# A change to a kernel

A Trainium2 kernel in raw Bass. Each change is traced through the code before it is run; then its result is given, and at the end why.

## The inputs

From the reference program:

~~~python
kernel_name = 'mk_adj_preln_d4_adj_256_8a90e8'
~~~

The reference program's inputs, by name, type and shape:

~~~text
x: float32 [2708, 256]
adj: float32 [2708, 2708]
L0_gnn_W: float32 [256, 256]
L0_gnn_a: float32 [512, 1]
L0_gnn_w_ih: float32 [768, 256]
L0_gnn_w_hh: float32 [768, 256]
L0_gnn_b_ih: float32 [768]
L0_gnn_b_hh: float32 [768]
L1_gnn_W: float32 [256, 256]
L2_gnn_W1: float32 [64, 256]
L2_gnn_W2: float32 [64, 64]
L2_gnn_W3: float32 [64, 256]
L2_gnn_U1: float32 [2, 256, 256]
L2_gnn_U2: float32 [2, 256, 256]
L2_gnn_ln_g: float32 [256]
L2_gnn_ln_b: float32 [256]
L3_gnn_W1: float32 [256, 32]
L3_gnn_W2: float32 [32, 256, 256]
L3_gnn_b: float32 [32, 256]
~~~

## The kernel

This version passes the check below. Parts that the changes do not touch are left out, as marked.

~~~python
import concourse.bass as bass
from concourse import mybir
from contextlib import ExitStack
F32 = mybir.dt.float32
F16 = mybir.dt.float16
BF16 = mybir.dt.bfloat16
F8 = mybir.dt.float8e4
I32 = mybir.dt.int32
ALU = mybir.AluOpType
ACT = mybir.ActivationFunctionType
AX = mybir.AxisListType
N, D = 2708, 256
T = -(-N // 128)
# ... lines 14 to 35 left out
def pipelined(eng, stages, count=T):
    deepest = max(lag for lag, _ in stages)
    first = deepest + deepest % 2 + 2
    pairs = (count - first) // 2
    def step(s):
        for lag, f in stages:
            if 0 <= s - lag < count:
                f(s - lag, (s - lag) % 2)
    for s in range(first):
        step(s)
    with eng.Fori(0, pairs, 1) as i:
        for u in range(2):
            for lag, f in stages:
                f(i * 2 + (first + u - lag), (first + u - lag) % 2)
    for s in range(first + 2 * pairs, count + deepest):
        step(s)
class Chain:
    def __init__(self, eng, sem, base=0):
        self.eng, self.sem, self.base, self.n = eng, sem, base, 0
    def __call__(self, instruction):
        self.n += 1
        instruction.then_inc(self.sem, 1)
        self.eng.wait_ge(self.sem, self.base + self.n)
class Steps:
    def __init__(self, eng, sem):
        self.eng, self.sem, self.n = eng, sem, 0
    def __call__(self, instruction):
        self.n += 1
        instruction.then_inc(self.sem, 1)
        return self.n
    def after(self, k=None):
        self.eng.wait_ge(self.sem, k or self.n)
def reuse(eng, sem, t, per=1, buffers=2):
    if not (isinstance(t, int) and t < buffers):
        eng.wait_ge(sem, t * per + (1 - buffers) * per)
def moved(eng, sem, t, k):
    eng.wait_ge(sem[k], t * 8 + (16 - 8 * k))
def reuse_moved(eng, sem, t, k):
    if not (isinstance(t, int) and t < 2):
        eng.wait_ge(sem[k], t * 8 - 8 * k)
def cols(a, t, width=D, off=0, n=None):
    return a[:, bass.ds(t * width + off, n or width)]
def hi(a, t, off=0, n=D):
    return cols(a, t, 2 * D, off, n)
def lo(a, t, off=0, n=D):
    return cols(a, t, 2 * D, D + off, n)
class Core:
    def __init__(self, nc, ctx):
        self.nc = nc
        sb = self.sb = lambda name, shape, dt=F32, c=ctx: c.enter_context(nc.sbuf_tensor(name, shape, dt))
        self.X = sb("X", [128, T * D])
        self.H = sb("H", [128, T * D])
        self.HL = sb("HL", [128, T * 2 * D], F16)
        self.idf = sb("idf", [128, 128])
        self.idh = sb("idh", [128, 128], F16)
        self.onesh = sb("onesh", [128, 1], F16)
        self.deg = sb("deg", [128, T])
        self.dinv = sb("dinv", [128, T])
        self.rdeg1 = sb("rdeg1", [128, T])
        self.bank = [ctx.enter_context(nc.psum_tensor(f"bank{b}", [128, BANK], F32)) for b in range(8)]
        self.fences = {e: ctx.enter_context(nc.semaphore(n)) for n, e in
                       (("act_fence", nc.scalar), ("pe_fence", nc.tensor), ("dve_fence", nc.vector),
                        ("pool_fence", nc.gpsimd))}
    def fence(self, eng):
        eng.sem_inc(self.fences[eng], 1)
def constants(core, x):
    nc = core.nc
    with nc.cleanup_on_exit(), ExitStack() as ctx:
        x_loaded = nc.alloc_semaphore("x_loaded")
        zeroed = nc.alloc_semaphore("zeroed")
        block = ctx.enter_context(nc.Block())
        @block.sync
        def _(sp):
            sp.dma_start(core.X[:].rearrange("p (t f) -> p t f", t=T),
                         x.rearrange("(t p) f -> p t f", p=128)).then_inc(x_loaded, 16)
            sp.wait_ge(x_loaded, 16)
        @block.gpsimd
        def _(pool):
            pool.memset(core.idf[:], 0.0).then_inc(zeroed, 1)
            pool.memset(core.idh[:], 0.0).then_inc(zeroed, 1)
            pool.memset(core.onesh[:], 1.0)
            pool.wait_ge(zeroed, 2)
            for m in (core.idf, core.idh):
                pool.affine_select(out=m[:], in_=m[:], compare_op=ALU.not_equal, fill=1.0, base=0,
                                   pattern=[[-1, 128]], channel_multiplier=1)
def rsqrt_vector(dve, root_ready, chain, v, r, root, a, b):
    dve.wait_ge(root_ready, 1)
    c = Chain(dve, chain)
    c(dve.reciprocal(a[:], root[:]))
    c(dve.tensor_tensor(b[:], a[:], a[:], ALU.mult))
    c(dve.tensor_tensor(b[:], b[:], v[:], ALU.mult))
    c(dve.tensor_scalar(b[:], b[:], -0.5, 1.5, ALU.mult, ALU.add))
    c(dve.tensor_tensor(r[:], a[:], b[:], ALU.mult))
def layernorm(core, name, src, relu=True, parts=False, scale_rows=None, affine=None, x_kept=None):
    nc, X, H, HL = core.nc, core.X, core.H, core.HL
    with nc.cleanup_on_exit(), ExitStack() as ctx:
        sem = {k: nc.alloc_semaphore(f"{name}_{k}")
# ... lines 133 to 139 stand in the diff
        if affine:
            gb = [sb(n, [128, D]) for n in ("g", "b")]
        block = ctx.enter_context(nc.Block())
        if affine:
            @block.sync
            def _(sp):
                for a, dram in zip(gb, affine):
                    sp.dma_start(a[:], dram.partition_broadcast(128)).then_inc(sem["affine_loaded"], 16)
                sp.dma_start(X[:].rearrange("p (t f) -> p t f", t=T),
                             x_kept.rearrange("(t p) f -> p t f", p=128)).then_inc(sem["affine_loaded"], 16)
# ... lines 150 to 164 stand in the diff
            dve.scalar_tensor_tensor(out=nmr[:], in0=m[:, 0, :], scalar=-1.0, in1=rstd[:],
                                     op0=ALU.mult, op1=ALU.mult).then_inc(sem["scales_ready"], 1)
            def split(t, k):
                reuse(dve, sem["lo_done"], t)
                dve.wait_ge(sem["rows_done"], t + 1)
                if scale_rows is None:
                    dve.tensor_scalar(u[k][:], cols(H, t), SH, None, ALU.mult).then_inc(sem["scaled"], 1)
                else:
                    dve.tensor_scalar(u[k][:], cols(H, t), cols(scale_rows, t, 1), SH,
                                      ALU.mult, ALU.mult).then_inc(sem["scaled"], 1)
            def low(t, k):
                dve.wait_ge(sem["hi_done"], t + 1)
                dve.tensor_tensor(lo(HL, t), u[k][:], hi(HL, t), ALU.subtract).then_inc(sem["lo_done"], 1)
            def scale_and_add(t, k):
                dve.wait_ge(sem["rows_done"], t + 1)
                c = Chain(dve, sem["affine_steps"], t * 2)
                c(dve.tensor_tensor(cols(H, t), cols(H, t), gb[0][:], ALU.mult))
                c(dve.tensor_tensor(cols(H, t), cols(H, t), gb[1][:], ALU.add))
                dve.tensor_tensor(cols(X, t), cols(X, t), cols(H, t), ALU.add)
            if affine:
                dve.wait_ge(sem["affine_loaded"], 48)
                pipelined(dve, [(0, scale_and_add)])
            if parts:
                pipelined(dve, [(0, split), (1, low)])
        @block.scalar
        def _(act):
            act.wait_ge(sem["var_ready"], 1)
            act.activation(root[:], ve[:], ACT.Sqrt).then_inc(sem["root_ready"], 1)
            act.wait_ge(sem["scales_ready"], 1)
            def rows(t, k):
                act.activation(cols(H, t), cols(src, t), ACT.Relu if relu else ACT.Identity,
                               bias=cols(nmr, t, 1), scale=cols(rstd, t, 1)).then_inc(sem["rows_done"], 1)
            def high(t, k):
                act.wait_ge(sem["scaled"], t + 1)
                core.fence(act)
                act.activation(hi(HL, t), u[k][:], ACT.Copy).then_inc(sem["hi_done"], 1)
            pipelined(act, [(0, rows), (1, high)] if parts else [(0, rows)])
def load_weight(sp, sem, dst, dram, rows=128):
    sp.dma_start(dst[:].rearrange("p (c n) -> p c n", n=dram.shape[1]),
                 dram.rearrange("(c p) n -> p c n", p=rows)).then_inc(sem, 16)
def transpose_parts(pe, ps, HL, t, idh):
    for c in range(2):
        pe.matmul(ps[:, c * 128:c * 128 + 128], hi(HL, t, c * 128, 128), idh[:], start=True, stop=False)
        last = pe.matmul(ps[:, c * 128:c * 128 + 128], lo(HL, t, c * 128, 128), idh[:],
                         start=False, stop=True)
    return last
def times_weight(pe, ps, xT, w, n=D, off=0, width=None, start=True, stop=True):
    width = width or n
    for c in range(2):
        last = pe.matmul(ps, xT[:, c * 128:c * 128 + 128], w[:, c * width + off:c * width + off + n],
                         start=start and c == 0, stop=stop and c == 1)
    return last
def attention_features(core, HLw, S, dB, dpB, dmin, W, a):
    nc, HL, idh = core.nc, core.HL, core.idh
    xt_bank, wh_bank = core.bank[0:2], core.bank[2:4]
    with nc.cleanup_on_exit(), ExitStack() as ctx:
        sem = lambda n: nc.alloc_semaphore(f"wh_{n}")
        loaded, xt_ready, xT_ready, wh_ready, hi_done, scores, scored, rep_ready, dB_done, tail, stored = (
            sem(n) for n in ("loaded", "xt_ready", "xT_ready", "wh_ready", "hi_done", "scores", "scored",
                             "rep_ready", "dB_done", "tail", "dB_ready"))
        sb = lambda n, s, d=F32: core.sb(f"wh_{n}", s, d, ctx)
        Wsb, aB = sb("W", [128, 2 * D]), sb("a", [128, 2 * D])
        xT = [sb(f"xT{k}", [128, D]) for k in range(2)]
        scr, sd = sb("scr", [128, 2 * D]), sb("sd", [128, 4])
        dcol, rep = sb("dcol", [128, T]), sb("rep", [128, NP])
        block = ctx.enter_context(nc.Block())
        @block.sync
        def _(sp):
            load_weight(sp, loaded, Wsb, W)
            sp.dma_start(aB[:], a.partition_broadcast(128)).then_inc(loaded, 16)
            sp.wait_ge(loaded, 32)
        @block.tensor
        def _(pe):
            pe.wait_ge(loaded, 32)
            def transposes(t, k):
                reuse(pe, xT_ready, t)
                transpose_parts(pe, xt_bank[k], HL, t, idh).then_inc(xt_ready, 1)
            def product(t, k):
                reuse(pe, scores, t, 2)
                pe.wait_ge(xT_ready, t + 1)
                times_weight(pe, wh_bank[k][:, 0:D], xT[k], Wsb).then_inc(wh_ready, 1)
            pipelined(pe, [(0, transposes), (1, product)])
# ... lines 247 to 255 left out
        def _(act):
# ... lines 257 to 260 left out
            def high(t, k):
                act.wait_ge(wh_ready, t + 1)
                core.fence(act)
                act.activation(hi(HLw, t), wh_bank[k][:, 0:D], ACT.Copy, scale=SH).then_inc(hi_done, 1)
            pipelined(act, [(0, evacuate), (1, high)])
# ... lines 266 to 270 left out
        def _(dve):
            dve.wait_ge(loaded, 32)
            def rest(t, k):
# ... lines 274 to 283 left out
                dve.tensor_copy(S[:, bass.ds(t, 1)], sd[:, 2 * k:2 * k + 1]).then_inc(scored, 1)
                dve.tensor_copy(dcol[:, bass.ds(t, 1)], sd[:, 2 * k + 1:2 * k + 2]).then_inc(scored, 1)
            pipelined(dve, [(0, rest)])
# ... lines 287 to 333 left out
def gat_gru(core, HLw, S, dpB, dmin, adj, adjT8, w_ih, w_hh, b_ih, b_hh):
    nc, X, H = core.nc, core.X, core.H
    p_bank, (a_bank, pv_bank, xt_bank, rz_bank, n_bank) = core.bank[0:3], core.bank[3:8]
    with nc.cleanup_on_exit(), ExitStack() as ctx:
        sem = lambda n: nc.alloc_semaphore(f"gat_{n}")
        sb = lambda n, s, d=F32: core.sb(f"gat_{n}", s, d, ctx)
        loaded, bias_sum, padded = sem("loaded"), sem("bias_sum"), sem("padded")
        adj_loaded, a8_stored = ([sem(f"{n}{k}") for k in range(2)] for n in ("adj_loaded", "a8_stored"))
        masked, small, exp_done, merged, p_ready, rs_ready = (
            sem(n) for n in ("masked", "small", "exp_done", "merged", "p_ready", "rs_ready"))
        pT_ready, hi_done, lo_done = sem("pT_ready"), sem("hi_done"), sem("lo_done")
        aT_ready, a8_done = sem("aT_ready"), sem("a8_done")
        pv_ready, hp_ready, xt_ready, xT_ready, gates_ready, gates_read = (
            sem(n) for n in ("pv_ready", "hp_ready", "xt_ready", "xT_ready", "gates_ready", "gates_read"))
        rz_done, reset_h, pre_n, n_done, gru_steps, updated = (
            sem(n) for n in ("rz_done", "reset_h", "pre_n", "n_done", "gru_steps", "updated"))
        wih, whh = sb("wih", [128, 6 * D]), sb("whh", [128, 6 * D])
        bi, bh = sb("bi", [128, 3 * D]), sb("bh", [128, 3 * D])
        A = [sb(f"A{k}", [128, NP]) for k in range(2)]
        P = [sb(f"P{k}", [128, NP]) for k in range(2)]
        E2 = sb("E2", [128, N])
        PhT = [core.HL[:, k * NP:(k + 1) * NP] for k in range(2)]
        PlT = [core.HL[:, (2 + k) * NP:(3 + k) * NP] for k in range(2)]
        a8 = [sb(f"a8{k}", [128, NP], F8) for k in range(2)]
        sm = sb("sm", [128, 16])
        rs = sb("rs", [128, 2])
        hp = [sb(f"hp{k}", [128, D]) for k in range(2)]
        hc = [sb(f"hc{k}", [128, D]) for k in range(2)]
        xT = [sb(f"xT{k}", [128, 2 * D]) for k in range(2)]
        rz = [sb(f"rz{k}", [128, 2 * D]) for k in range(2)]
        hn = [sb(f"hn{k}", [128, D]) for k in range(2)]
        inn = [sb(f"in{k}", [128, D]) for k in range(2)]
        sk = lambda k, j: sm[:, 8 * k + j:8 * k + j + 1]
        block = ctx.enter_context(nc.Block())
        @block.sync
        def _(sp):
            load_weight(sp, loaded, wih, w_ih)
            load_weight(sp, loaded, whh, w_hh)
            sp.dma_start(bi[:], b_ih.partition_broadcast(128)).then_inc(loaded, 16)
            sp.dma_start(bh[:], b_hh.partition_broadcast(128)).then_inc(loaded, 16)
            def load(t, k):
                reuse(sp, p_ready, t)
                reuse(sp, aT_ready, t, NCH)
                sp.dma_start(A[k][:], adj[bass.ds(t * 128, 128), :]).then_inc(adj_loaded[k], 16)
            def store(t, k):
                sp.wait_ge(a8_done, t * NCH + NCH)
                sp.dma_start(adjT8[bass.ds(t * 128, 128), :], a8[k][:].bitcast(F16)).then_inc(a8_stored[k], 16)
            pipelined(sp, [(0, load), (2, store)])
            for t in (T - 2, T - 1):
                moved(sp, a8_stored, t, t % 2)
        @block.gpsimd
        def _(pool):
            for k in range(2):
                pool.memset(P[k][:, N:NP], 0.0).then_inc(padded, 1)
        @block.vector
        def _(dve):
            dve.wait_ge(loaded, 64)
            dve.tensor_tensor(bi[:, 0:2 * D], bi[:, 0:2 * D], bh[:, 0:2 * D], ALU.add).then_inc(bias_sum, 1)
            dve.wait_ge(bias_sum, 1)
            def mask(t, k):
                reuse(dve, pT_ready, t, NCH)
                moved(dve, adj_loaded, t, k)
                c = Chain(dve, small, t * 7)
                core.fence(dve)
                c(dve.tensor_copy(sk(k, 0), S[:, bass.ds(t, 1)]))
                core.fence(dve)
                c(dve.tensor_tensor_reduce(out=P[k][:, 0:N], in0=A[k][:, 0:N], in1=dpB[:, 0:N], scale=1.0,
                                           scalar=0.0, op0=ALU.mult, op1=ALU.max, accum_out=sk(k, 1)))
                c(dve.tensor_tensor(sk(k, 2), sk(k, 0), dmin[:, 0:1], ALU.add))
                c(dve.tensor_tensor(sk(k, 3), sk(k, 2), sk(k, 1), ALU.add))
                c(dve.scalar_tensor_tensor(out=sk(k, 4), in0=sk(k, 3), scalar=SLOPE, in1=sk(k, 3),
                                           op0=ALU.mult, op1=ALU.max))
                c(dve.tensor_tensor(sk(k, 5), sk(k, 2), sk(k, 4), ALU.subtract))
                c(dve.scalar_tensor_tensor(out=sk(k, 6), in0=sk(k, 2), scalar=SLOPE, in1=sk(k, 4),
                                           op0=ALU.mult, op1=ALU.subtract))
            def probabilities(t, k):
                dve.wait_ge(exp_done, t * 2 + 2)
                dve.tensor_tensor(P[k][:, 0:N], P[k][:, 0:N], E2[:], ALU.max).then_inc(merged, 1)
                dve.wait_ge(merged, t + 1)
                dve.scalar_tensor_tensor(out=P[k][:, 0:N], in0=P[k][:, 0:N], scalar=1.0, in1=A[k][:, 0:N],
                                         op0=ALU.mult, op1=ALU.mult, accum_out=sk(k, 7)).then_inc(p_ready, 1)
            def lows(t, k):
# ... lines 416 to 428 stand in the diff
                dve.tensor_tensor(rz[k][:], rz_bank[:], bi[:, 0:2 * D], ALU.add).then_inc(gates_read, 1)
                dve.tensor_tensor(inn[k][:], n_bank[:, 0:D], bi[:, 2 * D:], ALU.add).then_inc(gates_read, 1)
                dve.tensor_tensor(hn[k][:], n_bank[:, D:], bh[:, 2 * D:], ALU.add).then_inc(gates_read, 1)
            def candidate(t, k):
                dve.wait_ge(rz_done, t + 1)
                dve.scalar_tensor_tensor(out=hn[k][:], in0=rz[k][:, 0:D], scalar=1.0, in1=hn[k][:],
                                         op0=ALU.add, op1=ALU.mult).then_inc(reset_h, 1)
                dve.wait_ge(reset_h, t + 1)
                dve.scalar_tensor_tensor(out=inn[k][:], in0=hn[k][:], scalar=0.5, in1=inn[k][:],
                                         op0=ALU.mult, op1=ALU.add).then_inc(pre_n, 1)
            def update(t, k):
                dve.wait_ge(n_done, t + 1)
                c = Chain(dve, gru_steps, t * 3)
                c(dve.tensor_tensor(hn[k][:], cols(H, t), inn[k][:], ALU.subtract))
                c(dve.scalar_tensor_tensor(out=hn[k][:], in0=rz[k][:, D:], scalar=1.0, in1=hn[k][:],
                                           op0=ALU.add, op1=ALU.mult))
# ... lines 445 to 452 stand in the diff
                reuse(act, merged, t, buffers=1)
                act.wait_ge(small, t * 7 + 7)
                act.activation(E2[:], P[k][:, 0:N], ACT.Exp, bias=sk(k, 6), scale=SLOPE).then_inc(exp_done, 1)
                act.activation(P[k][:, 0:N], P[k][:, 0:N], ACT.Exp, bias=sk(k, 5)).then_inc(exp_done, 1)
            def transposed(t, k):
                def adjacency(n, b, m):
                    act.wait_ge(aT_ready, t * NCH + n + 1)
                    core.fence(act)
                    act.activation(a8[k][:, b * 128:(b + m) * 128], a_bank[:, 0:m * 128], ACT.Copy,
                                   saturate=False).then_inc(a8_done, 1)
                reuse(act, pv_ready, t)
                reuse_moved(act, a8_stored, t, k)
                high_parts(act, p_bank, PhT[k], pT_ready, hi_done, t, adjacency)
            def features(t, k):
                reuse(act, gates_ready, t)
                act.wait_ge(xt_ready, t + 1)
                act.activation(xT[k][:], xt_bank[:], ACT.Copy).then_inc(xT_ready, 1)
            def sigmoids(t, k):
                act.wait_ge(gates_read, t * 3 + 3)
                act.activation(rz[k][:], rz[k][:], ACT.Tanh, scale=0.5).then_inc(rz_done, 1)
# ... lines 473 to 479 stand in the diff
            pe.wait_ge(loaded, 64)
            def transposes(t, k):
                def adjacency(n, b, m):
                    if not (isinstance(t, int) and t * NCH + n < 1):
                        pe.wait_ge(a8_done, t * NCH + n)
                    for j in range(m):
                        last = pe.transpose(a_bank[:, j * 128:j * 128 + 128],
                                            A[k][:, (b + j) * 128:(b + j) * 128 + 128], core.idf[:])
                    last.then_inc(aT_ready, 1)
                pe.wait_ge(p_ready, t + 1)
                transpose_rows(pe, p_bank, P[k], core.idf, lo_done, pT_ready, t, adjacency)
            def product(t, k):
                reuse(pe, hp_ready, t, 3, buffers=1)
                pe.wait_ge(lo_done, t * NCH + NCH)
                pe.wait_ge(a8_done, t * NCH + NCH)
                core.fence(pe)
                probabilities_times(pe, pv_bank[:, 0:D], PhT[k], PlT[k], HLw)
                for j in range(T):
                    last = pe.matmul(pv_bank[:, D:D + 1], a8[k][:, j * 128:j * 128 + 128], core.onesh[:],
                                     start=j == 0, stop=j == T - 1)
                last.then_inc(pv_ready, 1)
            def features(t, k):
                reuse(pe, xT_ready, t, buffers=1)
                pe.wait_ge(hp_ready, t * 3 + 3)
                for j, a in enumerate((hp[k], hp[k], hc[k], hc[k])):
                    last = pe.transpose(xt_bank[:, j * 128:j * 128 + 128],
                                        a[:, j % 2 * 128:j % 2 * 128 + 128], core.idf[:])
                last.then_inc(xt_ready, 1)
            def gates(t, k):
                reuse(pe, gates_read, t, 3, buffers=1)
                pe.wait_ge(xT_ready, t + 1)
                x_hp, x_h = xT[k][:, 0:D], xT[k][:, D:]
                times_weight(pe, rz_bank[:], x_hp, wih, 2 * D, 0, 3 * D, stop=False)
                times_weight(pe, rz_bank[:], x_h, whh, 2 * D, 0, 3 * D, start=False)
                times_weight(pe, n_bank[:, 0:D], x_hp, wih, D, 2 * D, 3 * D)
                times_weight(pe, n_bank[:, D:], x_h, whh, D, 2 * D, 3 * D).then_inc(gates_ready, 1)
            pipelined(pe, [(1, transposes), (3, features), (2, product), (3, gates)])
def degrees(core):
    nc, deg = core.nc, core.deg
    with nc.cleanup_on_exit(), ExitStack() as ctx:
        root_ready, newton, step = (nc.alloc_semaphore(f"deg_{n}") for n in ("root", "newton", "step"))
        root, a, b = (core.sb(f"deg_{n}_sb", [128, T], F32, ctx) for n in ("root", "a", "b"))
        block = ctx.enter_context(nc.Block())
        @block.scalar
        def _(act):
            act.activation(root[:], deg[:], ACT.Sqrt).then_inc(root_ready, 1)
        @block.vector
        def _(dve):
            c = Chain(dve, step)
            c(dve.tensor_scalar(a[:], deg[:], 1.0, None, ALU.add))
            c(dve.reciprocal(core.rdeg1[:], a[:]))
            rsqrt_vector(dve, root_ready, newton, deg, core.dinv, root, a, b)
def gcn(core, adjT8, W):
    nc, X, HL = core.nc, core.X, core.HL
    y_bank, t_bank, o_bank = core.bank[0:2], core.bank[2:4], core.bank[4:6]
    with nc.cleanup_on_exit(), ExitStack() as ctx:
        sem = lambda n: nc.alloc_semaphore(f"gcn_{n}")
        sb = lambda n, s, d=F32: core.sb(f"gcn_{n}", s, d, ctx)
        a8_loaded = [sem(f"a8_loaded{k}") for k in range(2)]
        loaded, y_ready, y_done, yt_ready, yT_ready, o_ready, added = (
            sem(n) for n in ("loaded", "y_ready", "y_done", "yt_ready", "yT_ready", "o_ready", "added"))
        Wsb = sb("W", [128, 2 * D])
        a8 = [sb(f"a8{k}", [128, NP], F8) for k in range(2)]
        y, yT = [sb(f"y{k}", [128, D]) for k in range(2)], [sb(f"yT{k}", [128, D]) for k in range(2)]
        block = ctx.enter_context(nc.Block())
        @block.sync
        def _(sp):
            load_weight(sp, loaded, Wsb, W)
            def load(t, k):
                reuse(sp, y_ready, t)
                sp.dma_start(a8[k][:].bitcast(F16), adjT8[bass.ds(t * 128, 128), :]).then_inc(a8_loaded[k], 16)
            pipelined(sp, [(0, load)])
        @block.tensor
        def _(pe):
            pe.wait_ge(loaded, 16)
            def product(t, k):
                reuse(pe, y_done, t)
                moved(pe, a8_loaded, t, k)
                core.fence(pe)
                adjacency_times(pe, y_bank[k][:, 0:D], a8[k], HL).then_inc(y_ready, 1)
# ... lines 560 to 570 left out
            pipelined(pe, [(0, product), (1, transposes), (2, weight)])
        @block.scalar
        def _(act):
# ... lines 574 to 577 left out
            pipelined(act, [(1, evacuate)])
        @block.vector
        def _(dve):
            def scale(t, k):
                reuse(dve, yt_ready, t)
                dve.wait_ge(y_ready, t + 1)
                dve.tensor_scalar(y[k][:], y_bank[k][:, 0:D], cols(core.dinv, t, 1), None,
                                  ALU.mult).then_inc(y_done, 1)
            def add(t, k):
                dve.wait_ge(o_ready, t + 1)
                dve.tensor_tensor(cols(X, t), cols(X, t), o_bank[k][:, 0:D], ALU.add).then_inc(added, 1)
            pipelined(dve, [(0, scale), (2, add)])
def keys(core, name, src, kT, W3, x_kept=None):
    nc = core.nc
    t_bank, k_bank = core.bank[0:2], core.bank[2:4]
    with nc.cleanup_on_exit(), ExitStack() as ctx:
        sem = lambda n: nc.alloc_semaphore(f"{name}_{n}")
# ... lines 595 to 607 left out
        def _(pe):
            pe.wait_ge(loaded, 16)
            def transposes(t, k):
                reuse(pe, xT_ready, t)
                transpose_parts(pe, t_bank[k], src, t, core.idh).then_inc(xt_ready, 1)
# ... lines 613 to 619 left out
            pipelined(pe, [(0, transposes), (1, product)])
        @block.scalar
        def _(act):
# ... lines 623 to 626 left out
            pipelined(act, [(0, evacuate)])
        @block.vector
        def _(dve):
            def keep(t, k):
                dve.wait_ge(k_ready, t + 1)
                dve.tensor_scalar(kT[:, bass.ds(t * 128, 128)], k_bank[k][0:DA, 0:128], 1.0, None,
                                  ALU.mult).then_inc(k_done, 1)
            pipelined(dve, [(0, keep)])
def diffusion_step(core, name, srcA, srcF, dstA, dstF, kT, adjT8, W1, W2, U1, U2):
# ... lines 636 to 638 left out
    with nc.cleanup_on_exit(), ExitStack() as ctx:
        sem = lambda n: nc.alloc_semaphore(f"{name}_{n}")
        sb = lambda n, s, d=F32: core.sb(f"{name}_{n}", s, d, ctx)
# ... lines 642 to 645 left out
        search, verified, extra, exact, flag, p_ready = (
            sem(n) for n in ("search", "verified", "extra", "exact", "flag", "p_ready"))
# ... lines 648 to 681 left out
        def _(sp):
# ... lines 683 to 686 left out
            def load(p, q):
                for j in range(2):
                    t = p * 2 + j
                    reuse(sp, pv_ready, t)
                    sp.dma_start(a8[j][:].bitcast(F16),
                                 adjT8[bass.ds(t * 128, 128), :]).then_inc(a8_loaded[j], 16)
            pipelined(sp, [(1, load)], T // 2)
        @block.gpsimd
        def _(pool):
# ... lines 696 to 699 left out
            def guess(p, q):
# ... lines 701 to 703 left out
                core.fence(pool)
# ... lines 705 to 724 left out
                core.fence(pool)
            pipelined(pool, [(0, guess)], T // 2)
        @block.tensor
        def _(pe):
            pe.wait_ge(loaded, 64)
            pe.wait_ge(padded, 3)
            def multiply(p, q):
                for j in range(2):
                    t = p * 2 + j
                    pe.wait_ge(p_ready, t + 1)
# ... lines 735 to 738 left out
                    core.fence(pe)
# ... lines 740 to 752 left out
            def logits(p, q):
                for j in range(2):
# ... lines 755 to 763 left out
                    core.fence(pe)
# ... lines 765 to 771 left out
            pipelined(pe, [(0, logits), (2, multiply)], T // 2)
        @block.scalar
        def _(act):
# ... lines 775 to 777 left out
            def products(t):
                act.wait_ge(taken, t * 2 + 2)
                if dstA is not None:
                    core.fence(act)
# ... lines 782 to 792 left out
            def logits(p, q):
                reuse(act, p_ready, p, 2)
# ... lines 795 to 826 left out
            pipelined(act, [(0, logits), (2, multiply_first), (0, exponentials), (2, multiply_between),
                            (0, guess), (2, multiply_last)], T // 2)
        @block.vector
        def _(dve):
            def lows(t, j):
                low_parts(dve, p_bank, PhT, PlT, hi_done, lo_done, t)
            def take(t, j):
# ... lines 834 to 839 left out
                dve.tensor_scalar(vf[:], f_bank[:, 0:D], cols(core.rdeg1, t, 1), None,
# ... lines 841 to 846 left out
            def update(t, j):
                dve.wait_ge(u_ready, t + 1)
                dve.tensor_tensor(cols(H, t), cols(H, t), pv_bank[:, D:], ALU.add).then_inc(u_added, 1)
# ... lines 850 to 868 left out
            def search_round(s, q, n, top):
# ... lines 870 to 892 left out
                if n:
                    s(dve.reciprocal(recip[:], diff[:, 2:4]))
# ... lines 895 to 1003 left out
            def top_p(p, q, others):
                dve.wait_ge(exp_done, p * 4 + 4)
                core.fence(dve)
# ... lines 1007 to 1029 left out
                core.fence(dve)
# ... lines 1031 to 1055 left out
                dve.reciprocal(rk[:, 0:2], need[:]).then_inc(p_ready, 2)
                dve.wait_ge(p_ready, p * 2 + 2)
# ... lines 1058 to 1060 left out
            def step(p, q, search=True, last=True, first=True, leftover=True):
                def others(n):
                    before = (p - 1) * 2
                    if n == 1 and leftover:
                        update(before - 1, 1)
                    if n == 3 and last:
                        lows(before, 0)
# ... lines 1068 to 1071 left out
                    if n == 5 and last:
                        update(before, 0)
                        lows(before + 1, 1)
# ... lines 1075 to 1081 left out
            def largest(p, q):
                for j in range(2):
                    t = p * 2 + j
                    dve.wait_ge(l_done, t * NL + NL)
                    core.fence(dve)
# ... lines 1087 to 1097 left out
            update(2 * G - 1, 1)
def filters(core, X3, W1, W2, b):
# ... lines 1100 to 1102 left out
    with nc.cleanup_on_exit(), ExitStack() as ctx:
        sem = lambda n: nc.alloc_semaphore(f"fil_{n}")
        sb = lambda n, s, d=F32: core.sb(f"fil_{n}", s, d, ctx)
# ... lines 1106 to 1134 left out
        def _(dve):
# ... lines 1136 to 1141 left out
            def lows(t, k):
# ... lines 1143 to 1162 left out
            def bias(t, k):
                dve.wait_ge(nb_ready, t + 1)
                dve.tensor_scalar(cols(H, t), n_bank[k][:, D:], 1.0, None, ALU.mult).then_inc(nb_done, 1)
            pipelined(dve, [(2, bias), (2, weigh), (3, low), (0, lows)])
        @block.scalar
        def _(act):
# ... lines 1169 to 1171 left out
            def features(t, k):
# ... lines 1173 to 1181 left out
            def high(t, k):
                act.wait_ge(scaled, t + 1)
                core.fence(act)
                act.activation(hi(X3, t), acc[k][:], ACT.Copy).then_inc(x_hi, 1)
            pipelined(act, [(0, features), (1, nodes), (2, high)])
        @block.tensor
        def _(pe):
# ... lines 1189 to 1216 left out
            pipelined(pe, [(0, transposes), (1, nodes), (2, bias), (2, products)])
def gather(core, X3, adjT8, out):
    nc, X, H = core.nc, core.X, core.H
    with nc.cleanup_on_exit(), ExitStack() as ctx:
        sem = lambda n: nc.alloc_semaphore(f"out_{n}")
# ... lines 1222 to 1227 left out
        def _(sp):
            def load(t, k):
                reuse(sp, ready, t)
                sp.dma_start(a8[k][:].bitcast(F16), adjT8[bass.ds(t * 128, 128), :]).then_inc(a8_loaded[k], 16)
            def store(t, k):
                sp.wait_ge(finished, t + 1)
                sp.dma_start(out[bass.ds(t * 128, 128), :], y[k][:]).then_inc(stored[k], 16)
            pipelined(sp, [(0, load), (2, store)])
# ... lines 1236 to 1238 left out
        def _(pe):
            def product(t, k):
                reuse(pe, summed, t)
                moved(pe, a8_loaded, t, k)
                core.fence(pe)
                adjacency_times(pe, core.bank[k][:, 0:D], a8[k], X3).then_inc(ready, 1)
            pipelined(pe, [(0, product)])
        @block.vector
        def _(dve):
            def add(t, k):
                reuse_moved(dve, stored, t, k)
                dve.wait_ge(ready, t + 1)
                dve.scalar_tensor_tensor(out=y[k][:], in0=core.bank[k][:, 0:D], scalar=1 / SX,
                                         in1=cols(H, t), op0=ALU.mult, op1=ALU.add).then_inc(summed, 1)
                dve.wait_ge(summed, t + 1)
                dve.scalar_tensor_tensor(out=y[k][:], in0=y[k][:], scalar=0.0, in1=cols(X, t),
                                         op0=ALU.max, op1=ALU.add).then_inc(finished, 1)
            pipelined(dve, [(0, add)])
# ... lines 1257 to 1259 left out
        core = Core(nc, whole)
# ... lines 1261 to 1265 left out
            S, dmin, dpB = (core.sb(n, [128, m], F32, ctx) for n, m in (("S", T), ("dmin", 1), ("dpB", NP)))
# ... lines 1267 to 1325 left out
~~~

## The check

Each version is built for the chip and then run in the instruction-level simulator with its race detector on. The run must end, and the outputs must be finite and agree with the reference within bounds. A version can fail by a data race, a semaphore race, a deadlock, NaN or inf, wrong values, a read of memory that it has not written, or a refusal by the build. The simulator fills memory that was never written with NaN and refuses most reads of bytes that still belong to an earlier tile.

## Change 1, to the kernel above

~~~diff
--- before.py
+++ after.py
@@ -133,7 +133,7 @@
                for k in ("stats_done", "aggregated", "var_ready", "root_ready", "newton", "scales_ready",
                          "rows_done", "scaled", "hi_done", "lo_done", "affine_loaded", "affine_steps")}
         sb = lambda n, s, d=F32: core.sb(f"{name}_{n}", s, d, ctx)
-        stats, mv2 = sb("stats", [128, 2, 6]), sb("mv2", [128, 2, 2])
+        stats = sb("stats", [128, T * 6])
         mv = sb("mv", [128, T * 2])
         ve, rstd, nmr, root, ta, tb = (sb(n, [128, T]) for n in ("ve", "rstd", "nmr", "root", "ta", "tb"))
         u = [sb(f"u{k}", [128, D]) for k in range(2)]
@@ -150,15 +150,12 @@
         @block.vector
         def _(dve):
             def statistics(t, k):
-                dve.bn_stats(stats[:, k, :], cols(src, t)).then_inc(sem["stats_done"], 1)
-                dve.wait_ge(sem["stats_done"], t + 1)
-                core.fence(dve)
-                dve.bn_aggr(mv2[:, k, :], stats[:, k, :]).then_inc(sem["aggregated"], 1)
-                dve.wait_ge(sem["aggregated"], t * 2 + 1)
-                dve.tensor_scalar(mv[:, bass.ds(t * 2, 2)], mv2[:, k, :], 1.0, None,
-                                  ALU.mult).then_inc(sem["aggregated"], 1)
+                dve.bn_stats(cols(stats, t, 6), cols(src, t)).then_inc(sem["stats_done"], 1)
             pipelined(dve, [(0, statistics)])
-            dve.wait_ge(sem["aggregated"], 2 * T)
+            dve.wait_ge(sem["stats_done"], T)
+            for t in range(T):
+                dve.bn_aggr(mv[:, 2 * t:2 * t + 2], stats[:, 6 * t:6 * t + 6]).then_inc(sem["aggregated"], 1)
+            dve.wait_ge(sem["aggregated"], T)
             m = mv[:].rearrange("p (t s) -> p s t", s=2)
             dve.tensor_scalar(ve[:], m[:, 1, :], EPS, None, ALU.add).then_inc(sem["var_ready"], 1)
             rsqrt_vector(dve, sem["root_ready"], sem["newton"], ve, rstd, root, ta, tb)
@@ -416,13 +413,16 @@
                 low_parts(dve, p_bank, PhT[k], PlT[k], hi_done, lo_done, t)
             def take_product(t, k):
                 reuse(dve, xt_ready, t)
-                dve.reciprocal(rs[:, k:k + 1], sk(k, 7)).then_inc(rs_ready, 1)
                 dve.wait_ge(rs_ready, t + 1)
                 dve.tensor_copy(hc[k][:], cols(H, t)).then_inc(hp_ready, 1)
                 dve.wait_ge(pv_ready, t + 1)
                 dve.tensor_scalar(hp[k][:], pv_bank[:, 0:D], rs[:, k:k + 1], 1 / (SP * SH),
                                   ALU.mult, ALU.mult).then_inc(hp_ready, 1)
                 dve.tensor_copy(core.deg[:, bass.ds(t, 1)], pv_bank[:, D:D + 1]).then_inc(hp_ready, 1)
+            def row_scale(t, k):
+                reuse(dve, hp_ready, t, 3)
+                dve.wait_ge(p_ready, t + 1)
+                dve.reciprocal(rs[:, k:k + 1], sk(k, 7)).then_inc(rs_ready, 1)
             def gates(t, k):
                 reuse(dve, updated, t)
                 dve.wait_ge(gates_ready, t + 1)
@@ -445,8 +445,8 @@
                 c(dve.scalar_tensor_tensor(out=hn[k][:], in0=hn[k][:], scalar=0.5, in1=inn[k][:],
                                            op0=ALU.mult, op1=ALU.add))
                 dve.tensor_tensor(cols(X, t), cols(X, t), hn[k][:], ALU.add).then_inc(updated, 1)
-            pipelined(dve, [(0, mask), (1, lows), (2, take_product), (0, probabilities),
-                            (5, update), (4, candidate), (3, gates)])
+            pipelined(dve, [(3, take_product), (0, mask), (1, row_scale), (6, update), (4, gates), (1, lows),
+                            (5, candidate), (0, probabilities)])
         @block.scalar
         def _(act):
             def exps(t, k):
@@ -473,7 +473,7 @@
             def tanh(t, k):
                 act.wait_ge(pre_n, t + 1)
                 act.activation(inn[k][:], inn[k][:], ACT.Tanh).then_inc(n_done, 1)
-            pipelined(act, [(0, exps), (1, transposed), (3, features), (4, tanh), (3, sigmoids)])
+            pipelined(act, [(1, transposed), (3, features), (0, exps), (4, sigmoids), (5, tanh)])
         @block.tensor
         def _(pe):
             pe.wait_ge(padded, 2)
~~~

### Trace

**Step 1. Hunks in order.**
- Layernorm allocation: `stats` goes from [128,2,6] to [128, T*6], and `mv2` goes.
- `statistics`: only `bn_stats` into columns 6t..6t+5, incrementing `stats_done`. A static loop of `bn_aggr` then writes `mv` directly, incrementing `aggregated` once per tile. The final wait changes from 2*T to T.
- `take_product`: loses its `reciprocal`. New `row_scale` waits on `hp_ready` and `p_ready`, writes `rs[:, k]`, increments `rs_ready`.
- DVE stages: take_product 2→3, gates 3→4, candidate 4→5, update 5→6, row_scale at 1, new order.
- ACT stages: transposed 1, features 3, exps 0, sigmoids 3→4, tanh 4→5, new order. PE and SP keep theirs.

**Step 2. Layernorm bytes and counts.** T = 22, so `stats` has 132 fp32 columns. For t = 0, 10, 21 the writes are columns 0..5, 60..65, 126..131: disjoint and inside. `pipelined` with deepest 0 has first = 2, pairs = 10, so 2 + 20 = 22 increments. `wait_ge(stats_done, 22)` is exact, and stands before the first `bn_aggr`. The removed waits are the per-tile `stats_done`, and the `aggregated` wait that protected `mv2`. Every tile now has its own columns and `mv2` is gone, and `wait_ge(stats_done, 22)` covers each `bn_aggr`'s read of what `bn_stats` wrote, so neither hazard is left open. The loop writes `mv` columns 2t, 2t+1, all 44, with 22 increments, and `wait_ge(aggregated, 22)` precedes the read of `m`. The removed fence only increments a semaphore; no printed line waits on it.

**Step 3. Operands and space.** `bn_stats` now has an output at a loop-held offset; SBUF, fp32, 24-byte step, so aligned. The old code already wrote `mv` at such an offset on this engine through `tensor_scalar`. The Trainium skill does not say anything against it for `bn_stats`. Each partition gives up 24 + 0 floats-worth of small buffers (12 in `stats`, 4 in `mv2`)... that count needs correcting.

**Step 4. Correction of step 3.** Old: 12 + 4 = 16 floats, 64 bytes. New: 132 floats, 528 bytes. Growth is 464 bytes in layernorm, too small to sum.

**Step 5. `rs` written before it is read?** At DVE step s the order is take_product(s-3), mask(s), row_scale(s-1), update(s-6), gates(s-4), lows(s-1), candidate(s-5), probabilities(s). row_scale(0) runs at s=1, take_product(0) at s=3, after `wait_ge(rs_ready, 1)`. At s=3 `rs_ready` is already 2, since row_scale(1) ran at s=2. The increments all come from one in-order engine, so a value of at least t+1 includes that of t.

**Step 6. `rs` overwritten too early?** row_scale(2) at s=3 waits `hp_ready >= 2*3-3 = 3`. take_product(0), first in that same step, brings it to 3. Middle: s=12, row_scale(11) waits 30, take_product(9) gives 30. Last: s=22, row_scale(21) waits 60, take_product(19) gives 60. The order in the list decides this and is right; no self-wait forever.

**Step 7. `sk(k,7)`.** row_scale(t) waits `p_ready >= t+1`, incremented by the op with `accum_out=sk(k, 7)` in probabilities(t), one step earlier. This also covers the same-engine read-after-write that the Trainium skill's VectorE page says the DRAIN does not protect. Can probabilities(t+2) overwrite it during the read? It is issued a step later on VectorE, whose queue the skill calls strict FIFO. Between them probabilities(t+1) does `wait_ge(merged, t+2)` on an op issued after row_scale(t), and the `small` chain of mask(t+2) waits too. Ordered.

**Step 8. rz, hn, inn, two slots.** gates(t) at step t+4 waits `updated >= t-1`, given by update(t-2), also at step t+4 but earlier in the list. At s=6: update(0), then gates(2) waits 1. Holds. candidate(t) at t+5 waits `rz_done` from sigmoids(t) at ACT step t+4; tanh(t) at ACT t+5 waits `pre_n` from candidate(t); update(t) at t+6 waits `n_done`. Each is produced before it is needed.

**Step 9. hp, hc, pv_bank.** take_product(t) waits `xt_ready >= t-1`, so features(t-2) has read the slot. product(t) waits `hp_ready >= 3t`, so pv_bank is drained, the `deg` copy being the third increment. rz_bank and n_bank: PE gates(t) waits `gates_read >= 3t`, all three reads of gates(t-1).

**Step 10. Is there a cycle with PE?** PE step s: transposes(s-1), features(s-3), product(s-2), gates(s-3). DVE take_product(s-3) needs product(s-3), PE step s-1. That step needs before it transposes(s-2) (its lows at DVE s-1), features(s-4) (take_product(s-4), DVE s-1), and itself `hp_ready >= 3(s-3)` (take_product(s-4)). No need reaches DVE step s. PE features(s-3) needs take_product(s-3), first in DVE step s. PE gates(s-3) needs DVE gates(s-4) in step s, which needs PE gates(s-4) from PE step s-1. Acyclic. The internals of `transpose_rows` and `low_parts` are left out; their stages stay at 1.

**Step 11. Is there a cycle with ACT?** ACT step s: transposed(s-1) needs PE transposes(s-1), lows(s-1) to free banks, and pv_ready s-2 (product(s-3), PE step s-1). lows(s-1) is preceded in DVE step s by mask(s), row_scale(s-1), update(s-6) (tanh(s-6), ACT step s-1) and gates(s-4) (xT from ACT features(s-4), step s-1). None needs exps(s). mask(s) needs pT_ready for s-2 and A loaded: SP load(s) waits for p_ready and aT_ready of s-2, and SP store(s-3) before it waits a8_done from ACT step s-2. ACT features(s-3) needs PE features(s-3), after take_product(s-3): earlier in DVE step s. exps(s) needs mask(s) and merged of s-1. probabilities(s), last on DVE, needs exps(s). candidate(s-5) before it needs sigmoids(s-5), ACT step s-1. sigmoids(s-4) needs gates(s-4). tanh(s-5) needs candidate(s-5). No loop closes.

**Step 12. Trips and parity.** DVE: deepest 6, first 8, pairs 7, loop 8..21, tail to 27. ACT: deepest 5, first 8, pairs 7, tail to 26. Update in the loop starts at t=2, the smallest tile there, so every unguarded `reuse` wait has a non-negative threshold that is right. Every stage runs 22 times: `hp_ready` ends at 66, `updated` at 22.

**Step 13. Weighing.** No fault appears in the printed lines. The riskiest new access is the write of `rs[:, k]` two tiles ahead; `reuse(dve, hp_ready, t, 3)` with take_product ahead of row_scale closes it. What is left is the `bn_stats` output at a loop-held offset and the omitted helpers. The forecast is a pass.

Verdict before the run: it passes the check (chance of passing: 88 in 100).

### Result

The version passed the check.

## Why change 1 passed

A near version failed with a data race:

~~~text
RaceCondition: Single-core race (core 0)
WRITE(gat_rs) without proper synchronization with prior op READ(gat_rs) which is DVE instruction #788, but this WRITE is only synchronized with DVE instructions through #786.
Prior Instruction I-1468 : DVE TensorScalarPtr wait:S[gat_pv_ready]>=20 out=[dt.float32@gat_hp1_set:[[256, 128], [1, 256]]] in=[dt.float32@bank4_set:[[512, 128], [1, 256]], dt.float32@gat_rs_set+1:[[2, 128], [1, 1]], 0.00000011920928955078125] op0=AluOpType.mult reverse0=False op1=AluOpType.mult reverse1=False apply_transpose=False is_tensor_scalar_addr=False is_scalar_tensor_tensor=False is_tensor_tensor_scan=False negate_second_output=False  update:S[gat_hp_ready]++1
[cut]
~~~

From that version to this one:

~~~diff
--- before.py
+++ after.py
@@ -421,4 +421,5 @@
                 dve.tensor_copy(core.deg[:, bass.ds(t, 1)], pv_bank[:, D:D + 1]).then_inc(hp_ready, 1)
             def row_scale(t, k):
+                reuse(dve, hp_ready, t, 3)
                 dve.wait_ge(p_ready, t + 1)
                 dve.reciprocal(rs[:, k:k + 1], sk(k, 7)).then_inc(rs_ready, 1)
~~~

The tightest place is `rs`: two columns, now written by `row_scale` two tiles after the tile that `take_product` may still be reading. The deciding rule is the checker's, as its message shows: issue order on VectorE does not order the write after the read; a wait or an explicit drain must. Here `reuse(dve, hp_ready, t, 3)` is that wait.

The near version differs only in lacking this line. Its message names the read: `wait:S[gat_pv_ready]>=20` is `take_product(19)`, reading column 1 of `gat_rs`. The write is likely `row_scale(21)`, in the same step 22. Its remaining wait, `p_ready >= 22`, comes from `probabilities(21)` in step 21, issued before that read; the message agrees that the write is ordered only through #786, while the read is #788. In steps up to 21, `mask` stands between the two, and its `small` chain waits on operations issued after the read. That likely hid the gap, since step 22 has no `mask(22)`.

With the line, `row_scale(21)` waits for `hp_ready >= 60`. `take_product(19)` brings the count to 60, and stands first in the stage list, so the wait is both sufficient and reachable.

On a chip. No chip run of this version is shown, and a pass in the simulator leaves that open.

The trace in hindsight. The forecast was right. Step 6 decided it: its thresholds 3, 30 and 60 recount correctly, and step 22 is the place the near version's message shows. Step 3 is false in "24 + 0 floats-worth": the old `stats` and `mv2` held 12 + 4 = 16 floats, as step 4 corrects; growth is 528 - 64 = 464 bytes. The other numbers recount correctly, including loop steps 8 to 21 and tails to 27 and 26. Steps 10 and 11 rest partly on left-out helpers, `transpose_rows`, `low_parts` and `high_parts`. The result settles that they do not deadlock with the new stages, and that the build takes the `bn_stats` output at a loop-held offset.

To carry over. When a write to a two-slot buffer is moved to an earlier pipeline stage than its reader, check that a wait covers the reader of two tiles before, also in the tail steps where a neighbouring stage and its waits no longer run. Check too that the stage list issues that reader before the wait.
